# A change to a kernel

A Trainium2 kernel in raw Bass. Each change is traced through the code before it is run; then its result is given, and at the end why.

## The inputs

The reference program's inputs, by name, type and shape:

~~~text
x: float32 [64, 64, 128]
ctx_1024: float32 [64, 64, 128]
mask_BxS2_ik1: int32 [64, 64]
L0_attn_W_qkv: float32 [384, 128]
L0_attn_W_proj: float32 [128, 128]
L0_xattn_Wq: float32 [128, 128]
L0_xattn_bq: float32 [128]
L0_xattn_Wk: float32 [128, 128]
L0_xattn_bk: float32 [128]
L0_xattn_Wv: float32 [128, 128]
L0_xattn_bv: float32 [128]
L0_xattn_Wo: float32 [128, 128]
L0_xattn_bo: float32 [128]
L0_xattn_temperature: float32 [16, 1, 1]
L0_ffn_router_w: float32 [8, 128]
L0_ffn_router_b: float32 [8]
L0_ffn_gate_w: float32 [8, 512, 128]
L0_ffn_up_w: float32 [8, 512, 128]
L0_ffn_down_w: float32 [8, 128, 512]
L1_attn_Wq: float32 [128, 1024]
L1_attn_Wk: float32 [128, 1024]
L1_attn_Wv: float32 [128, 1024]
L1_attn_Wo: float32 [1024, 128]
L1_attn_bo: float32 [128]
L1_ffn_clip_x: float32 [1]
L1_ffn_clip_down: float32 [1]
L1_ffn_w_gate: float32 [352, 128]
L1_ffn_w_up: float32 [352, 128]
L1_ffn_w_down: float32 [128, 352]
~~~

## The kernel

This version passes the check below. Parts that the changes do not touch are left out, as marked.

~~~python
from contextlib import ExitStack
import numpy as np
import concourse.bass as bass
from concourse import mybir
P = 128
B, T, C = 64, 64, 128
NU = B * T // P
H = 16
D0 = C // H
EPS = 1e-5
NEG = -1e30
F32 = mybir.dt.float32
# ... lines 13 to 16 left out
AX = mybir.AxisListType
# ... lines 18 to 21 left out
    step(0, 0, prev=False, nxt=True)
# ... lines 23 to 27 left out
def run_blocks_far(eng, n_blocks, prologue, step, epilogue):
    prologue()
    step(0, 0, prev=False, nxt=2)
# ... lines 31 to 33 left out
    for blk in range(n_blocks - 3, n_blocks):
        step(blk, blk % 2, prev=True, nxt=min(2, n_blocks - 1 - blk))
    epilogue()
def wait_here(eng, sem, value, passed):
    eng.wait_ge(sem, value)
    eng.sem_inc(passed, 1)
def all_statistics(nc, dve, k, stats, mv, var_eps, stats_done, var_ready):
    for reads, write in ((k.X, lambda u: nc.vector.bn_stats(stats[:, u, :], k.X[:, u, :])),
# ... lines 42 to 45 left out
        dve.wait_ge(stats_done, 1 if reads is k.X else 2)
    nc.vector.tensor_scalar(var_eps[:], mv[:, :, 1], EPS, None, ALU.add).then_inc(var_ready, 1)
# ... lines 48 to 50 left out
def load_phase(nc, k):
    with ExitStack() as ctx:
# ... lines 53 to 58 left out
        def _(sp):
            for _, staged, name in narrowed:
                sp.dma_start(staged[:], k.d[name]).then_inc(staged_in, 16)
            sp.dma_start(k.ident[:], k.d["c_ident"]).then_inc(k.loaded, 16)
            sp.dma_start(k.ones_row[:], k.d["c_ones_row"]).then_inc(k.loaded, 16)
            sp.dma_start(k.X[:], k.d["x"].rearrange("(u r) t d -> (r t) u d", r=2)).then_inc(k.loaded, 16)
        @block.vector
        def _(dve):
            dve.wait_ge(staged_in, 16 * len(narrowed))
            for dst, staged, _ in narrowed:
                nc.vector.tensor_copy(dst[:], staged[:])
def narrow_attention_phase(nc, k, cross):
    UB = 4
    NB = NU // UB
# ... lines 73 to 84 stand in the diff
        def sb(name, shape, dt=F32):
            return ctx.enter_context(nc.sbuf_tensor(f"{n}_{name}", shape, dt))
        def ps(name, shape):
            return ctx.enter_context(nc.psum_tensor(f"{n}_{name}_ps", shape, F32))
        def sem(name):
# ... lines 90 to 108 stand in the diff
        var_eps = sb("var_eps", [P, UB])
        minus_half = sb("minus_half", [P, UB])
# ... lines 111 to 163 stand in the diff
        def ahead(blk, u, p, by):
            return (blk, u + by, p) if u + by < UB else (blk + 1, u + by - UB, 1 - p)
# ... lines 166 to 337 stand in the diff
            def evacuate_xT(nb):
                act.wait_ge(xnT_ps, nb + 1)
# ... lines 340 to 377 stand in the diff
                                     scale=1.0 if cross else float(D0) ** -0.5).then_inc(e_ready, 1)
            def evacuate_e(blk, u):
                n_ = blk * UB + u
                act.wait_ge(et_ps, n_ + 1)
                if later(blk, 1) or u >= 2:
# ... lines 383 to 414 stand in the diff
                for u in range(UB):
                    last = nc.vector.bn_stats(stats[:, u, :], k.X[:, nb * UB + u, :])
                last.then_inc(stats_done, 1)
                wait_here(dve, stats_done, nb * 2 + 1, passed)
# ... lines 419 to 422 left out
                nc.vector.tensor_scalar(var_eps[:], mv[:, :, 1], EPS, None, ALU.add).then_inc(var_ready, 1)
            def normalise(nb):
                dve.wait_ge(rstd_ready, nb + 1)
# ... lines 426 to 430 left out
                last.then_inc(xn_ready, 1)
            def subtract_max(blk, u):
                n_ = blk * UB + u
                dve.wait_ge(s_ps, n_ + 1)
                src = S_ps[u % 2][:].rearrange("p r (j t) -> p (r j) t", t=T)
                nc.vector.tensor_reduce(row_max[:, u % 2, :], src, AX.X, ALU.max).then_inc(max_done, 1)
                dve.wait_ge(max_done, n_ + 1)
# ... lines 438 to 465 stand in the diff
                dve.wait_ge(k.loaded, 3 * 16)
                statistics(0)
                normalise(0)
                dve.wait_ge(weights, 16 * N_WEIGHTS)
                if cross:
                    nc.vector.reciprocal(temp[:], temp[:]).then_inc(q_tables, 1)
# ... lines 472 to 500 stand in the diff
    F = 512
    FC = F // P
# ... lines 503 to 505 left out
        def sb(name, shape, dt=F32):
            return ctx.enter_context(nc.sbuf_tensor(f"m0_{name}", shape, dt))
# ... lines 508 to 517 left out
def router_phase(nc, k, LG, gate_w, up_w, down_w, w_loaded):
    UB = 4
    NB = NU // UB
    NE = 8
    d = k.d
    with ExitStack() as ctx:
        def sb(name, shape, dt=F32):
            return ctx.enter_context(nc.sbuf_tensor(f"r_{name}", shape, dt))
        def sem(name):
            return nc.alloc_semaphore(f"r_{name}")
# ... lines 528 to 532 left out
        minus_half = sb("minus_half", [P, NU])
        rstd = sb("rstd", [P, NU])
        xn = sb("xn", [P, 2, UB, C])
        xnT = sb("xnT", [P, 2, UB * P])
# ... lines 537 to 539 left out
        setup = sem("setup")
        stats_done = sem("stats_done")
        var_ready = sem("var_ready")
        rstd_ready = sem("rstd_ready")
        xn_ready = sem("xn_ready")
# ... lines 545 to 549 left out
        passed = sem("passed")
        block = ctx.enter_context(nc.Block())
        def later(blk, least):
            return not isinstance(blk, int) or blk >= least
# ... lines 554 to 560 left out
        def _(sp):
# ... lines 562 to 565 left out
            def body(blk, p):
                wait_here(sp, xn_ready, blk + 1, passed)
                rows = k.xn_rows[bass.ds(blk * (UB * P), UB * P), :].rearrange("(u t) c -> t u c", t=P)
                sp.dma_start(rows, xn[:, p]).then_inc(kept[p], 16)
# ... lines 570 to 573 left out
        def _(pool):
            nc.gpsimd.memset(minus_half[:], -0.5).then_inc(setup, 1)
            pool.wait_ge(setup, 1)
# ... lines 577 to 592 left out
            def transpose_x(blk, p):
                pe.wait_ge(xn_ready, blk + 1)
                if later(blk, 2):
                    pe.wait_ge(xnT_ready, blk - 1)
                for u in range(UB):
                    mm = nc.tensor.transpose(T_ps[p][:, u * P:(u + 1) * P], xn[:, p, u, :], k.ident[:])
                mm.then_inc(xnT_ps, 1)
# ... lines 600 to 609 left out
        def _(act):
            def evacuate_xT(blk, p):
                act.wait_ge(xnT_ps, blk + 1)
                if later(blk, 2):
                    act.wait_ge(l_ps, blk - 1)
                nc.scalar.activation(xnT[:, p, :], T_ps[p][:], ACT.Copy).then_inc(xnT_ready, 1)
# ... lines 616 to 642 left out
def plan_phase(nc, k, LG, experts, tokens):
# ... lines 644 to 648 left out
    with ExitStack() as ctx:
        def sb(name, shape, dt=F32):
            return ctx.enter_context(nc.sbuf_tensor(f"p_{name}", shape, dt))
        def sem(name):
            return nc.alloc_semaphore(f"p_{name}")
# ... lines 654 to 721 left out
        def _(dve):
# ... lines 723 to 747 left out
            src = 0
            reach = 1
            while reach < NU:
# ... lines 751 to 753 left out
                src, reach = 1 - src, reach * 2
# ... lines 755 to 800 left out
def expert_phase(nc, k, experts, tokens, gate_w, up_w, down_w, w_loaded, NT):
# ... lines 802 to 804 left out
    with ExitStack() as ctx:
        def sb(name, shape, dt=F32):
            return ctx.enter_context(nc.sbuf_tensor(f"e_{name}", shape, dt))
        def ps(name):
            return ctx.enter_context(nc.psum_tensor(f"e_{name}_ps", [P, 512], F32))
        def sem(name):
            return nc.alloc_semaphore(f"e_{name}")
# ... lines 812 to 819 left out
        G_ps = [ps(f"G{i}") for i in range(2)]
# ... lines 821 to 836 left out
        passed = sem("passed")
        block = ctx.enter_context(nc.Block())
        def later(t, least):
            return not isinstance(t, int) or t >= least
# ... lines 841 to 967 left out
def wide_attention_phase(nc, k):
    UB = 2
    NB = NU // UB
    BB = 2 * UB
    TOK = UB * P
    D1 = 64
    G = H // 4
# ... lines 975 to 978 left out
        def sb(name, shape, dt=F32):
            return ctx.enter_context(nc.sbuf_tensor(f"{n}_{name}", shape, dt))
        def ps(name, shape):
            return ctx.enter_context(nc.psum_tensor(f"{n}_{name}_ps", shape, F32))
        def sem(name):
            return nc.alloc_semaphore(f"{n}_{name}")
        where = sb("where", [P, 2, 2, UB], I32)
        expert_rows = sb("expert_rows", [P, 2, 2, UB, C])
        wq = sb("wq", [P, G, 2, P])
        wk = sb("wk", [P, G, 2, P])
        wv = sb("wv", [P, G, 4 * D1])
        wo = sb("wo", [P, G, 2, C])
        bo = sb("bo", [1, C])
        cos = sb("cos", [P, T])
        sin = sb("sin", [P, T])
        parity = sb("parity", [P, 2])
# ... lines 995 to 997 left out
        minus_half = sb("minus_half", [P, UB])
        rstd = sb("rstd", [P, UB])
        xn = sb("xn", [P, UB, C])
        xnT = sb("xnT", [P, 2, TOK])
# ... lines 1002 to 1006 left out
        KT = sb("KT", [P, 2, 2, TOK])
        V = sb("V", [P, 2, BB, 2, P])
        row_max = sb("row_max", [P, 2, BB])
        row_sum = sb("row_sum", [P, 2 * BB])
        rsum = sb("rsum", [P, 2, 2 * BB])
        E = sb("E", [P, 2, 512])
        ET = sb("ET", [P, 2, 512])
        OT = sb("OT", [P, 2, 2, TOK])
        Q_ps = ps("Q", [P, 512])
        K_ps = ps("K", [P, 512])
        V_ps = ps("V", [P, 512])
        S_ps = ps("S", [P, 512])
        ET_ps = ps("ET", [P, 512])
        PV_ps = ps("PV", [P, 2, 512])
        Y_ps = ps("Y", [P, 512])
        weights = sem("weights")
        setup = sem("setup")
# ... lines 1024 to 1028 left out
        rstd_ready = sem("rstd_ready")
        xn_ready = sem("xn_ready")
        xnT_ps = sem("xnT_ps")
        xnT_ready = sem("xnT_ready")
        q_ps = sem("q_ps")
        k_ps = sem("k_ps")
        v_ps = sem("v_ps")
# ... lines 1036 to 1041 left out
        v_ready = sem("v_ready")
        s_ps = sem("s_ps")
        max_done = sem("max_done")
        d_ready = sem("d_ready")
        e_ready = sem("e_ready")
        sum_done = sem("sum_done")
        rsum_ready = sem("rsum_ready")
        en_ready = sem("en_ready")
        et_ps = sem("et_ps")
        et_ready = sem("et_ready")
        pv_ps = sem("pv_ps")
        ot_ready = sem("ot_ready")
        y_ps = sem("y_ps")
        x_done = sem("x_done")
        passed = sem("passed")
        N_WEIGHTS = 8
# ... lines 1058 to 1060 left out
        def later(blk, least):
            return not isinstance(blk, int) or blk >= least
# ... lines 1063 to 1069 left out
            def power(nb):
                pool.wait_ge(var_ready, nb + 1)
                nc.gpsimd.tensor_tensor(rstd[:], var_eps[:], minus_half[:], ALU.pow).then_inc(rstd_ready, 1)
# ... lines 1073 to 1087 left out
            def normalise_e(blk, g):
                n_ = blk * G + g
                pool.wait_ge(rsum_ready, n_ + 1)
                e = E[:, g % 2, :].rearrange("p (r t) -> p r t", t=T)
                nc.gpsimd.tensor_tensor(e, e, rsum[:, g % 2, :].unsqueeze(2).broadcast_to([P, 2 * BB, T]), ALU.mult)\
                    .then_inc(en_ready, 1)
# ... lines 1094 to 1129 left out
            def transpose_x(nb, p):
                pe.wait_ge(xn_ready, nb + 1)
                if later(nb, 1):
                    pe.wait_ge(pq_ready, nb * G)
                for u in range(UB):
                    mm = nc.tensor.transpose(Q_ps[:, u * P:(u + 1) * P], xn[:, u, :], k.ident[:])
                mm.then_inc(xnT_ps, 1)
# ... lines 1137 to 1234 left out
            def evacuate_xT(nb, p):
                act.wait_ge(xnT_ps, nb + 1)
                if later(nb, 2):
                    act.wait_ge(v_ps, (nb - 1) * G)
                nc.scalar.activation(xnT[:, p, :], Q_ps[:, 0:TOK], ACT.Copy).then_inc(xnT_ready, 1)
# ... lines 1240 to 1428 left out
    UB = 4
    NB = NU // UB
    BB = 2 * UB
    TOK = UB * P
# ... lines 1433 to 1435 left out
        def sb(name, shape, dt=F32):
            return ctx.enter_context(nc.sbuf_tensor(f"{n}_{name}", shape, dt))
        def ps(name, shape):
            return ctx.enter_context(nc.psum_tensor(f"{n}_{name}_ps", shape, F32))
        def sem(name):
            return nc.alloc_semaphore(f"{n}_{name}")
        ctxT = sb("ctxT", [P, 2, TOK])
# ... lines 1443 to 1448 left out
        minus_half = sb("minus_half", [P, NU])
        rstd = sb("rstd", [P, NU])
        xn = sb("xn", [P, 2, UB, C])
        xnT = sb("xnT", [P, 2, TOK])
        row_max = sb("row_max", [P, 2, UB])
        row_sum = sb("row_sum", [P, UB])
        rsum = sb("rsum", [P, 2, UB])
        E = sb("E", [P, 2, UB, T])
        ET = sb("ET", [T, TOK])
        xT_ps = ps("xT", [P, 512])
        S_ps = [ps(f"S{i}", [P, 512]) for i in range(2)]
        ET_ps = ps("ET", [P, 512])
        PV_ps = ps("PV", [P, 512])
        loaded = sem("loaded")
        ctx_in = [sem("ctx_in0"), sem("ctx_in1")]
        setup = sem("setup")
        stats_done = sem("stats_done")
        var_ready = sem("var_ready")
        rstd_ready = sem("rstd_ready")
        xn_ready = sem("xn_ready")
        xnT_ps = sem("xnT_ps")
        xnT_ready = sem("xnT_ready")
        s_ps = sem("s_ps")
        pad_ready = sem("pad_ready")
        max_done = sem("max_done")
        sum_done = sem("sum_done")
        d_ready = sem("d_ready")
        e_ready = sem("e_ready")
        en_ready = sem("en_ready")
        et_ps = sem("et_ps")
        et_ready = sem("et_ready")
        pv_ps = sem("pv_ps")
        x_done = sem("x_done")
        passed = sem("passed")
        block = ctx.enter_context(nc.Block())
        def later(blk, least):
            return not isinstance(blk, int) or blk >= least
# ... lines 1486 to 1488 left out
            def load_ctx(nb, p):
                if later(nb, 2):
                    wait_here(sp, pv_ps, nb - 1, passed)
                sp.dma_start(ctxT[:, p, :], d["ctxT"][:, bass.ds(nb * TOK, TOK)]).then_inc(ctx_in[p], 16)
                sp.dma_start(ctxK[:, p, :, :], d["ctxK"][:, bass.ds(nb * BB, BB), :]).then_inc(ctx_in[p], 16)
# ... lines 1494 to 1507 left out
            def transpose_x(nb, p):
                pe.wait_ge(xn_ready, nb + 1)
                if later(nb, 1):
                    pe.wait_ge(xnT_ready, nb)
                for u in range(UB):
                    mm = nc.tensor.transpose(xT_ps[:, u * P:(u + 1) * P], xn[:, p, u, :], k.ident[:])
                mm.then_inc(xnT_ps, 1)
# ... lines 1515 to 1545 left out
            def prologue():
                transpose_x(0, 0)
                transpose_x(1, 1)
                pe.wait_ge(pad_ready, 1)
                scores(0, 0)
# ... lines 1551 to 1560 left out
            def evacuate_xT(nb, p):
                act.wait_ge(xnT_ps, nb + 1)
                if later(nb, 2):
                    act.wait_ge(s_ps, nb - 1)
                nc.scalar.activation(xnT[:, p, :], xT_ps[:], ACT.Copy).then_inc(xnT_ready, 1)
# ... lines 1566 to 1568 left out
            def prologue():
                evacuate_xT(0, 0)
                evacuate_xT(1, 1)
                exponentials(0, 0)
# ... lines 1573 to 1632 left out
def quantised_ffn_phase(nc, k):
    UB = 4
    NB = NU // UB
    TOK = UB * P
    I = k.d["L1_ffn_w_down"].shape[1]
    NC = (I + P - 1) // P
    ROWS = [min(P, I - c * P) for c in range(NC)]
    n = "q1"
    d = k.d
    with ExitStack() as ctx:
        def sb(name, shape, dt=F32):
            return ctx.enter_context(nc.sbuf_tensor(f"{n}_{name}", shape, dt))
        def ps(name, shape, dt=F32):
            return ctx.enter_context(nc.psum_tensor(f"{n}_{name}_ps", shape, dt))
        def sem(name):
            return nc.alloc_semaphore(f"{n}_{name}")
# ... lines 1649 to 1663 left out
        minus_half = sb("minus_half", [P, NU])
# ... lines 1665 to 1669 left out
        scale = sb("scale", [P, 2])
# ... lines 1671 to 1681 left out
        T_ps = ps("T", [P, 1024], BF16)
        G_ps = [ps(f"G{i}", [P, 512]) for i in range(2)]
# ... lines 1684 to 1686 left out
        setup = sem("setup")
        stats_done = sem("stats_done")
        var_ready = sem("var_ready")
        rstd_ready = sem("rstd_ready")
# ... lines 1691 to 1719 left out
        passed = sem("passed")
        out_d = k.out.rearrange("(u r) t d -> (r t) u d", r=2)
        block = ctx.enter_context(nc.Block())
        def later(blk, least):
            return not isinstance(blk, int) or blk >= least
# ... lines 1725 to 1811 left out
        def _(act):
# ... lines 1813 to 1823 left out
            def up(blk, p):
# ... lines 1825 to 1832 left out
                for c in range(NC):
# ... lines 1834 to 1838 left out
                    nc.scalar.activation(act_g[0:ROWS[c], r, :], G_ps[r][0:ROWS[c], :], ACT.Silu,
                                         scale=gu_scale[0:ROWS[c], c:c + 1]).then_inc(silu_ready, 1)
# ... lines 1841 to 1849 left out
        def _(dve):
# ... lines 1851 to 1954 left out
            def output(blk, p):
# ... lines 1956 to 1959 left out
                nc.vector.tensor_tensor(y3, D_ps[p][:].rearrange("p (u c) -> p u c", c=C),
                                        out_row[:].unsqueeze(1).broadcast_to([P, UB, C]), ALU.mult).then_inc(y_scaled, 1)
                dve.wait_ge(y_scaled, blk + 1)
                nc.vector.tensor_tensor(y3, y3, k.X[:, bass.ds(blk * UB, UB), :], ALU.add).then_inc(y_ready, 1)
# ... lines 1964 to 1974 left out
def decoder_kernel(nc, dram, out):
# ... lines 1976 to 1978 left out
    with ExitStack() as ctx:
        def sb(name, shape, dt=F32):
            return ctx.enter_context(nc.sbuf_tensor(name, shape, dt))
        k.X = sb("X", [P, NU, C])
        k.ident = sb("ident", [P, P])
        k.ones_row = sb("ones_row", [1, 512])
        k.causal_queries = sb("causal_queries", [P, P], BF16)
        k.causal_keys = sb("causal_keys", [P, 512], BF16)
# ... lines 1987 to 1990 left out
        k.xn_rows = nc.dram_tensor("xn_rows", (NU * P, C), F32, kind="Internal").ap()
# ... lines 1992 to 1994 left out
        run_phase(nc, narrow_attention_phase, k, cross=False)
        run_phase(nc, narrow_attention_phase, k, cross=True)
# ... lines 1997 to 2000 left out
def constants():
# ... lines 2002 to 2004 left out
    return {
# ... lines 2006 to 2008 left out
        "c_rank": np.tile(8.0 - np.arange(8, dtype=np.float32), (P, 1)),
        "c_tile_no": np.tile(np.arange(2 * NU + 8, dtype=np.float32), (P, 1)),
        "c_row_no": np.tile(np.arange(P, dtype=np.float32), (P, 1)),
        "c_token_no": (np.arange(NU)[None, None, :] * P + np.arange(P)[:, None, None]).astype(np.float32),
        "c_of_batch": (np.arange(P)[None, :] // T == np.arange(2)[:, None]).astype(np.float32),
        "c_ones_row": np.ones((1, 512), np.float32),
        "c_causal_queries": np.tile(np.eye(T), (2, 2)).astype(np.float32),
# ... lines 2016 to 2022 stand in the diff
def laid_out(inputs):
    a = {name: np.asarray(v) for name, v in inputs.items()}
    f = {"x": a["x"], "ctxT": a["ctx_1024"].reshape(B * T, C).T,
         "ctxK": a["ctx_1024"].transpose(1, 0, 2), "mask": a["mask_BxS2_ik1"].reshape(NU, 2, T).transpose(1, 0, 2).reshape(2, NU * T)}
    for n in ("w_gate", "w_up", "w_down"):
        f[f"L1_ffn_{n}"] = a[f"L1_ffn_{n}"]
    f["L1_ffn_clips"] = np.broadcast_to(np.stack([a["L1_ffn_clip_x"], a["L1_ffn_clip_down"]], 1), (P, 2))
    qkv = a["L0_attn_W_qkv"]
# ... lines 2031 to 2042 stand in the diff
    for n in ("gate_w", "up_w"):
        f[f"L0_ffn_{n}"] = a[f"L0_ffn_{n}"].transpose(2, 0, 1).reshape(C, -1)
    f["L0_ffn_down_w"] = a["L0_ffn_down_w"].reshape(8, C, 4, P).transpose(3, 0, 2, 1).reshape(P, -1)
    for n in "qk":
        f[f"L1_attn_w{n}"] = a[f"L1_attn_W{n}"].reshape(C, 4, 4, 32, 2).transpose(0, 1, 4, 2, 3).reshape(C, 4, 2, P)
# ... lines 2048 to 2064 left out
~~~

## The check

Each version is built for the chip and then run in the instruction-level simulator with its race detector on. The run must end, and the outputs must be finite and agree with the reference within bounds. A version can fail by a data race, a semaphore race, a deadlock, NaN or inf, wrong values, a read of memory that it has not written, or a refusal by the build. The simulator fills memory that was never written with NaN and refuses most reads of bytes that still belong to an earlier tile. The race detector takes semaphore waits and drains, with what follows from them, as order. Queue order serves between TensorE's matmuls and transposes, except in the row-tile case below; on another engine it does not order a compute instruction's write after an earlier compute instruction's read, whatever the distance. It also counts as data races, when nothing orders them, two engines on one PSUM bank and 32-partition quadrant, reads included; two matmuls from different row tiles of one tiling mode into one bank and quadrant; and two Pool instructions in which different Q7 cores both read or both write the same 16 partitions, the cores being counted from each operand's start partition. A wait on an engine's compute instruction covers its earlier compute instructions. Most reads of SBUF or PSUM bytes last written under another tensor's name are refused, padding included.

## Change 1, to the kernel above

~~~diff
--- before.py
+++ after.py
@@ -73,12 +73,9 @@
     BB = 2 * UB
     TOK = UB * P
     HALF = H // 2
-    PAIRS = HALF // 2
-    QUADS = H // 4
-    ROWS = 2 * H // 2
-    POOL_ROWS = 8
+    PAIRS = H // 2
     LAG = 2
-    QW = 2 * 2 * D0
+    VW = 2 * D0 + 2
     n = "x0" if cross else "a0"
     d = k.d
     with ExitStack() as ctx:
@@ -90,19 +87,17 @@
             return nc.alloc_semaphore(f"{n}_{name}")
         wq = sb("wq", [P, C])
         wk = sb("wk", [P, C])
-        wv = sb("wv", [P, C])
+        wv = sb("wv", [P, 2, C // 2])
         wo = sb("wo", [P, C])
-        wo_of = sb("wo_of", [P, 2, C])
-        parity = sb("parity", [P, 2])
         bq = sb("bq", [P, 1])
         bk = sb("bk", [P, 1])
-        bv = sb("bv", [1, C])
+        bv = sb("bv", [P, 1])
         bo = sb("bo", [1, C])
+        bias_row = sb("bias_row", [P, C])
         temp = sb("temp", [P, 1])
         qscale = sb("qscale", [P, 1])
+        qbias = sb("qbias", [P, 1])
         of_head = sb("of_head", [P, HALF])
-        q_factor = sb("q_factor", [P, HALF])
-        q_offset = sb("q_offset", [P, HALF])
         ctxT = sb("ctxT", [P, 2, TOK])
         stats = sb("stats", [P, UB, 6])
         mv = sb("mv", [P, UB, 2])
@@ -111,53 +106,57 @@
         rstd = sb("rstd", [P, UB])
         xn = sb("xn", [P, UB, C])
         xnT = sb("xnT", [P, TOK])
-        QX = sb("QX", [P, 2, BB, HALF * T])
-        KT = sb("KT", [P, 2, TOK])
-        V = sb("V", [P, 2, BB, QUADS * (P + QW)])
-        row_max = sb("row_max", [P, 2, ROWS])
-        E = sb("E", [P, 2, ROWS * T])
-        ET = sb("ET", [P, 2, ROWS * T])
-        row_sum = sb("row_sum", [P, ROWS])
-        rsum = sb("rsum", [P, 2, ROWS])
-        OT = sb("OT", [P, 2, 2, TOK])
+        QT = sb("QT", [P, 2, TOK])
+        KT = sb("KT", [P, TOK])
+        KX = sb("KX", [P, 2, BB, HALF * T])
+        VB = sb("VB", [P, 2, BB * PAIRS, VW])
+        row_max = sb("row_max", [P, 2, H])
+        E = sb("E", [P, 2, H * T])
+        ET = sb("ET", [P, 2, PAIRS * P])
+        rsum = sb("rsum", [P, H])
+        O = sb("O", [P, 2, UB, C])
+        OT = sb("OT", [P, TOK])
         S_ps = [ps(f"S{i}", [P, 2, 512]) for i in range(2)]
-        ET_ps = ps("ET", [P, 2 * 512])
+        ET_ps = ps("ET", [P, PAIRS * P])
         PV_ps = ps("PV", [P, 512])
         G_ps = ps("G", [P, 512])
         weights = sem("weights")
         ctx_in = [sem("ctx_in0"), sem("ctx_in1")]
-        setup = sem("setup")
-        wo_split = sem("wo_split")
+        half_set = sem("half_set")
+        v_zeroed = sem("v_zeroed")
+        v_framed = sem("v_framed")
         stats_done = sem("stats_done")
-        max_done = sem("max_done")
-        sum_done = sem("sum_done")
-        q_tables = sem("q_tables")
         var_ready = sem("var_ready")
         rstd_ready = sem("rstd_ready")
+        q_tables = sem("q_tables")
+        bias_ps = sem("bias_ps")
+        bias_ready = sem("bias_ready")
         xn_ready = sem("xn_ready")
+        x_biased = sem("x_biased")
         xnT_ps = sem("xnT_ps")
         xnT_ready = sem("xnT_ready")
+        k_ps = sem("k_ps")
         q_ps = sem("q_ps")
-        k_ps = sem("k_ps")
         v_ps = sem("v_ps")
-        qx_ready = sem("qx_ready")
         kT_ready = sem("kT_ready")
+        kx_ready = sem("kx_ready")
+        qT_ready = sem("qT_ready")
         v_ready = sem("v_ready")
         s_ps = sem("s_ps")
+        max_done = sem("max_done")
         d_ready = sem("d_ready")
         e_ready = sem("e_ready")
-        rsum_ready = sem("rsum_ready")
-        en_ready = sem("en_ready")
-        en_dve = sem("en_dve")
         et_ps = sem("et_ps")
         et_ready = sem("et_ready")
         pv_ps = sem("pv_ps")
-        ot_ready = sem("ot_ready")
+        rsum_ready = sem("rsum_ready")
+        o_ready = sem("o_ready")
+        oT_ps = sem("oT_ps")
+        oT_ready = sem("oT_ready")
         y_ps = sem("y_ps")
         x_done = sem("x_done")
         passed = sem("passed")
-        N_WEIGHTS = 11 if cross else 6
-        Q_TABLES = 4 if cross else 0
+        N_WEIGHTS = 10 if cross else 5
         block = ctx.enter_context(nc.Block())
         def later(number, least):
             return not isinstance(number, int) or number >= least
@@ -166,172 +165,190 @@
         @block.sync
         def _(sp):
             w = "L0_xattn_" if cross else "L0_attn_"
-            names = [(wq, w + "wqT"), (wk, w + "wkT"), (wv, w + "wvT"), (wo, w + "woT"), (of_head, "c_of_head"),
-                     (parity, "c_narrow_parity")]
+            names = [(wk, w + "wkT"), (wq, w + "wqT"), (of_head, "c_of_head"), (wo, w + "woT")]
             if cross:
                 names += [(t, w + name) for t, name in ((bq, "bq"), (bk, "bk"), (bv, "bv"), (bo, "bo"), (temp, "temp"))]
             for dst, name in names:
                 sp.dma_start(dst[:], d[name]).then_inc(weights, 16)
+            sp.dma_start(wv[:], d[w + "wvT"]).then_inc(weights, 16)
             def load_ctx(nb, p):
                 if cross:
                     sp.dma_start(ctxT[:, p, :], d["ctxT"][:, bass.ds(nb * TOK, TOK)]).then_inc(ctx_in[p], 16)
+            def prologue():
+                load_ctx(0, 0)
+                load_ctx(1, 1)
             def step(blk, p, prev, nxt):
-                if nxt and cross:
-                    if prev:
-                        wait_here(sp, v_ps, blk, passed)
-                    load_ctx(blk + 1, 1 - p)
-            run_blocks_far(sp, NB, lambda: load_ctx(0, 0), step, lambda: None)
+                if nxt == 2 and cross:
+                    wait_here(sp, v_ps, blk + 1, passed)
+                    load_ctx(blk + 2, p)
+            run_blocks_far(sp, NB, prologue, step, lambda: None)
         @block.gpsimd
         def _(pool):
             def power(nb):
                 pool.wait_ge(var_ready, nb + 1)
                 nc.gpsimd.tensor_tensor(rstd[:], var_eps[:], minus_half[:], ALU.pow).then_inc(rstd_ready, 1)
-            def normalise_e(blk, u):
-                pool.wait_ge(rsum_ready, blk * UB + u + 1)
-                e = E[:, u % 2, 0:POOL_ROWS * T].rearrange("p (r t) -> p r t", t=T)
-                r = rsum[:, u % 2, 0:POOL_ROWS].unsqueeze(2).broadcast_to([P, POOL_ROWS, T])
-                nc.gpsimd.tensor_tensor(e, e, r, ALU.mult).then_inc(en_ready, 1)
+            def spread_k(nb, p):
+                if later(nb, 2):
+                    pool.wait_ge(s_ps, (nb - 1) * UB)
+                wait_here(pool, kT_ready, nb + 1, passed)
+                src = KT[:].rearrange("c (b t) -> c b t", t=T)
+                for h in range(HALF):
+                    last = nc.gpsimd.tensor_scalar(KX[:, p, :, h * T:(h + 1) * T], src, of_head[:, h:h + 1], 1.0,
+                                                   ALU.mult, ALU.mult)
+                last.then_inc(kx_ready, 1)
+            def add_bias(blk):
+                if cross:
+                    pool.wait_ge(xn_ready, blk + 1)
+                    x = k.X[:, bass.ds(blk * UB, UB), :]
+                    nc.gpsimd.tensor_tensor(x, x, bias_row[:].unsqueeze(1).broadcast_to([P, UB, C]), ALU.add)\
+                        .then_inc(x_biased, 1)
             def prologue():
-                nc.gpsimd.memset(minus_half[:], -0.5).then_inc(setup, 1)
-                pool.wait_ge(setup, 1)
+                nc.gpsimd.memset(minus_half[:], -0.5).then_inc(half_set, 1)
+                pool.wait_ge(half_set, 1)
                 power(0)
-                pool.wait_ge(rstd_ready, 1)
-                nc.gpsimd.memset(V[:], 0.0).then_inc(setup, 1)
-                pool.wait_ge(setup, 2)
+                nc.gpsimd.memset(VB[:], 0.0).then_inc(v_zeroed, 1)
+                pool.wait_ge(v_zeroed, 1)
+                for r in range(2):
+                    one = VB[64 * r:64 * r + 64, :, :, 2 * D0 + r:2 * D0 + r + 1]
+                    nc.gpsimd.memset(one, 1.0).then_inc(v_framed, 1)
+                    pool.wait_ge(v_framed, r + 1)
+                pool.wait_ge(weights, 16 * N_WEIGHTS)
+                spread_k(0, 0)
                 power(1)
-                normalise_e(0, 0)
-                normalise_e(0, 1)
+                if cross:
+                    pool.wait_ge(bias_ready, 1)
             def step(blk, p, prev, nxt):
-                for u in range(UB):
-                    if u + LAG < UB or nxt:
-                        normalise_e(*ahead(blk, u, p, LAG)[:2])
-                    if u == 2 and nxt == 2:
-                        power(blk + 2)
+                if nxt == 2:
+                    power(blk + 2)
+                if nxt:
+                    spread_k(blk + 1, 1 - p)
+                add_bias(blk)
             run_blocks_far(pool, NB, prologue, step, lambda: None)
         @block.tensor
         def _(pe):
             def transpose_x(nb):
                 pe.wait_ge(xn_ready, nb + 1)
-                if later(nb, 1):
-                    pe.wait_ge(v_ready, nb)
                 for u in range(UB):
                     mm = nc.tensor.transpose(G_ps[:, u * P:(u + 1) * P], xn[:, u, :], k.ident[:])
                 mm.then_inc(xnT_ps, 1)
-            def project_q(nb):
+            def project_k(nb, p):
                 pe.wait_ge(xnT_ready, nb + 1)
-                nc.tensor.matmul(G_ps[:], wq[:], xnT[:], start=True, stop=True).then_inc(q_ps, 1)
-            def project_k(nb, p):
                 if cross:
                     pe.wait_ge(ctx_in[p], (nb // 2 + 1) * 16)
-                pe.wait_ge(qx_ready, nb + 1)
                 src = ctxT[:, p, :] if cross else xnT[:]
                 nc.tensor.matmul(G_ps[:], wk[:], src, start=True, stop=True).then_inc(k_ps, 1)
+            def project_q(nb):
+                pe.wait_ge(kT_ready, nb + 1)
+                nc.tensor.matmul(G_ps[:], wq[:], xnT[:], start=True, stop=True).then_inc(q_ps, 1)
             def project_v(nb, p):
-                pe.wait_ge(kT_ready, nb + 1)
-                for u in range(UB):
-                    src = ctxT[:, p, u * P:(u + 1) * P] if cross else xnT[:, u * P:(u + 1) * P]
-                    out = G_ps[:, u * P:(u + 1) * P]
-                    mm = nc.tensor.matmul(out, src, wv[:], start=True, stop=not cross)
-                    if cross:
-                        mm = nc.tensor.matmul(out, k.ones_row[0:1, 0:P], bv[:], start=False, stop=True)
+                pe.wait_ge(qT_ready, nb + 1)
+                for ub in range(BB):
+                    tok = slice(ub * T, (ub + 1) * T)
+                    src = ctxT[:, p, tok] if cross else xnT[:, tok]
+                    for r in range(2):
+                        mm = nc.tensor.matmul(G_ps[64 * r:64 * r + 64, ub * T:(ub + 1) * T], src, wv[:, r, :],
+                                              start=True, stop=True)
                 mm.then_inc(v_ps, 1)
-            def scores(blk, u, p, b):
+            def scores(blk, u, p):
                 n_ = blk * UB + u
-                if u == 0 and b == 0:
-                    pe.wait_ge(qx_ready, blk + 1)
-                    pe.wait_ge(kT_ready, blk + 1)
-                if b == 0 and (later(blk, 1) or u >= 2):
-                    pe.wait_ge(d_ready, n_ - 1)
+                if u == 0:
+                    pe.wait_ge(kx_ready, blk + 1)
+                    pe.wait_ge(qT_ready, blk + 1)
+                if later(blk, 1) or u >= 2:
+                    wait_here(pe, d_ready, n_ - 1, passed)
+                bank = S_ps[u % 2]
                 rows = [slice(64 * r, 64 * r + 64) for r in range(2)]
-                bank = [S_ps[u % 2][:, r, :] for r in range(2)]
-                if not cross and b == 0:
+                if not cross:
+                    for b in range(2):
+                        for r in range(2):
+                            nc.tensor.matmul(bank[rows[b], r, :], k.causal_queries[rows[r], 0:T], k.causal_keys[rows[r], :],
+                                             start=True, stop=False)
+                for b in range(2):
                     for r in range(2):
-                        nc.tensor.matmul(bank[r], k.causal_queries[rows[r], :], k.causal_keys[rows[r], :],
-                                         start=True, stop=False)
-                for j in range(PAIRS):
-                    for r in range(2):
-                        at = (b * PAIRS + j) * T
-                        token = (2 * u + b) * T
-                        mm = nc.tensor.matmul(bank[r][:, at:at + T],
-                                              QX[rows[r], p, 2 * u + b, 2 * j * T:2 * (j + 1) * T],
-                                              KT[rows[r], p, token:token + T], start=cross,
-                                              stop=cross or (b == 1 and j == PAIRS - 1))
-                if b == 1:
-                    mm.then_inc(s_ps, 1)
+                        at = 2 * u + b
+                        mm = nc.tensor.matmul(bank[rows[b], r, :], QT[rows[r], p, at * T:(at + 1) * T],
+                                              KX[rows[r], p, at, :], start=cross, stop=True)
+                mm.then_inc(s_ps, 1)
             def transpose_e(blk, u):
                 n_ = blk * UB + u
-                pe.wait_ge(en_ready, n_ + 1)
-                pe.wait_ge(en_dve, n_ + 1)
+                pe.wait_ge(e_ready, n_ + 1)
                 if later(n_, 1):
                     pe.wait_ge(et_ready, n_)
-                for b in range(2):
-                    for j in range(QUADS):
-                        at = (b * QUADS + j) * P
-                        src = (j // 2 * 2 + b) * 256 + j % 2 * P
-                        mm = nc.tensor.transpose(ET_ps[:, at:at + P], E[:, u % 2, src:src + P], k.ident[:])
+                for j in range(PAIRS):
+                    mm = nc.tensor.transpose(ET_ps[:, j * P:(j + 1) * P], E[:, u % 2, j * P:(j + 1) * P], k.ident[:])
                 mm.then_inc(et_ps, 1)
-            def weigh_values(blk, u, p, b):
+            def weigh_values(blk, u, p):
                 n_ = blk * UB + u
-                if b == 0:
-                    if u == 0:
-                        pe.wait_ge(v_ready, blk + 1)
-                    pe.wait_ge(et_ready, n_ + 1)
-                    if later(n_, 1):
-                        pe.wait_ge(ot_ready, n_)
-                for j in range(QUADS):
-                    at = b * QUADS + j
-                    mm = nc.tensor.matmul(PV_ps[:, b * P:(b + 1) * P], V[:, p, 2 * u + b, j * P:(j + 1) * P],
-                                          ET[:, u % 2, at * P:(at + 1) * P], start=(j == 0), stop=(j == QUADS - 1))
-                if b == 1:
-                    mm.then_inc(pv_ps, 1)
-            def project_o(blk, p):
-                pe.wait_ge(ot_ready, (blk + 1) * UB)
-                for u in range(UB):
-                    out = G_ps[:, u * P:(u + 1) * P]
-                    for h in range(2):
-                        mm = nc.tensor.matmul(out, OT[:, p, h, u * P:(u + 1) * P], wo_of[:, h, :], start=(h == 0),
-                                              stop=(h == 1 and not cross))
-                    if cross:
-                        mm = nc.tensor.matmul(out, k.ones_row[0:1, 0:P], bo[:], start=False, stop=True)
+                if u == 0:
+                    pe.wait_ge(v_ready, blk + 1)
+                pe.wait_ge(et_ready, n_ + 1)
+                if later(n_, 1):
+                    pe.wait_ge(o_ready, n_)
+                for j in range(PAIRS):
+                    for b in range(2):
+                        mm = nc.tensor.matmul(PV_ps[64 * b:64 * b + 64, j * VW:(j + 1) * VW],
+                                              ET[:, u % 2, j * P + b * T:j * P + (b + 1) * T],
+                                              VB[:, p, (2 * u + b) * PAIRS + j, :], start=True, stop=True)
+                mm.then_inc(pv_ps, 1)
+            def turn_o(blk, p):
+                pe.wait_ge(o_ready, (blk + 1) * UB)
+                for u in range(UB):
+                    mm = nc.tensor.transpose(G_ps[:, u * P:(u + 1) * P], O[:, p, u, :], k.ident[:])
+                mm.then_inc(oT_ps, 1)
+            def project_o(blk):
+                pe.wait_ge(oT_ready, blk + 1)
+                for u in range(UB):
+                    mm = nc.tensor.matmul(G_ps[:, u * P:(u + 1) * P], OT[:, u * P:(u + 1) * P], wo[:], start=True, stop=True)
                 mm.then_inc(y_ps, 1)
             def prologue():
                 pe.wait_ge(k.loaded, 3 * 16)
+                pe.wait_ge(weights, 16 * N_WEIGHTS)
+                if cross:
+                    nc.tensor.matmul(PV_ps[:, 0:C], bv[:, 0:1].broadcast_to([P, P]), wo[:], start=True, stop=False)
+                    nc.tensor.matmul(PV_ps[:, 0:C], k.ones_row[0:1, 0:P], bo[:], start=False, stop=True).then_inc(bias_ps, 1)
                 transpose_x(0)
-                pe.wait_ge(weights, 16 * N_WEIGHTS)
+                project_k(0, 0)
                 project_q(0)
-                project_k(0, 0)
                 project_v(0, 0)
                 for u in range(LAG):
-                    for b in range(2):
-                        scores(0, u, 0, b)
+                    scores(0, u, 0)
+                pe.wait_ge(v_ready, 1)
+                transpose_x(1)
+                project_k(1, 1)
                 transpose_e(0, 0)
-                pe.wait_ge(wo_split, 2)
+                if cross:
+                    pe.wait_ge(bias_ready, 1)
             def step(blk, p, prev, nxt):
                 for u in range(UB):
                     if u + LAG < UB or nxt:
-                        scores(*ahead(blk, u, p, LAG), 0)
-                    weigh_values(blk, u, p, 0)
-                    if u + LAG < UB or nxt:
-                        scores(*ahead(blk, u, p, LAG), 1)
-                    if u == 3 and prev:
-                        pe.wait_ge(x_done, blk)
+                        scores(*ahead(blk, u, p, LAG))
+                    if u == 0 and nxt:
+                        project_q(blk + 1)
+                    if u == 1 and prev:
+                        if nxt:
+                            pe.wait_ge(v_ready, blk + 2)
+                        else:
+                            pe.wait_ge(x_done, blk - 1)
+                        turn_o(blk - 1, 1 - p)
+                    if u == 3 and nxt == 2:
+                        if prev:
+                            pe.wait_ge(x_done, blk)
+                        else:
+                            pe.wait_ge(v_ready, blk + 2)
+                        transpose_x(blk + 2)
                     if u + 1 < UB or nxt:
                         transpose_e(*ahead(blk, u, p, 1)[:2])
+                    weigh_values(blk, u, p)
                     if u == 0 and nxt:
-                        transpose_x(blk + 1)
-                    if u == 1 and nxt:
-                        project_k(blk + 1, 1 - p)
-                    weigh_values(blk, u, p, 1)
-                    if u == 0 and nxt:
-                        project_q(blk + 1)
-                    if u == 1 and nxt:
                         project_v(blk + 1, 1 - p)
-                    if u == 2 and prev:
-                        if nxt:
-                            pe.wait_ge(v_ready, blk + 2)
-                        project_o(blk - 1, 1 - p)
+                    if u == 1 and prev:
+                        project_o(blk - 1)
+                    if u == 3 and nxt == 2:
+                        project_k(blk + 2, p)
             def epilogue():
-                project_o(NB - 1, (NB - 1) % 2)
+                pe.wait_ge(x_done, NB - 1)
+                turn_o(NB - 1, (NB - 1) % 2)
+                project_o(NB - 1)
             run_blocks_far(pe, NB, prologue, step, epilogue)
         @block.scalar
         def _(act):
@@ -340,38 +357,37 @@
                 if later(nb, 1):
                     act.wait_ge(v_ps, nb)
                 nc.scalar.activation(xnT[:], G_ps[:], ACT.Copy).then_inc(xnT_ready, 1)
-            def spread_q(nb, p):
+            def evacuate_k(nb):
+                act.wait_ge(k_ps, nb + 1)
+                if later(nb, 1):
+                    act.wait_ge(kx_ready, nb)
+                if cross:
+                    nc.scalar.activation(KT[:], G_ps[:], ACT.Identity, bias=bk[:, 0:1]).then_inc(kT_ready, 1)
+                else:
+                    nc.scalar.activation(KT[:], G_ps[:], ACT.Copy).then_inc(kT_ready, 1)
+            def evacuate_q(nb, p):
                 act.wait_ge(q_ps, nb + 1)
                 if later(nb, 2):
                     act.wait_ge(s_ps, (nb - 1) * UB)
-                src = G_ps[:].rearrange("c (b t) -> c b t", t=T)
-                for h in range(HALF):
-                    dst = QX[:, p, :, h * T:(h + 1) * T]
-                    if cross:
-                        last = nc.scalar.activation(dst, src, ACT.Identity, bias=q_offset[:, h:h + 1],
-                                                    scale=q_factor[:, h:h + 1])
-                    else:
-                        last = nc.scalar.activation(dst, src, ACT.Copy, scale=of_head[:, h:h + 1])
-                last.then_inc(qx_ready, 1)
-            def evacuate_k(nb, p):
-                act.wait_ge(k_ps, nb + 1)
-                if later(nb, 2):
-                    act.wait_ge(s_ps, (nb - 1) * UB)
                 if cross:
-                    nc.scalar.activation(KT[:, p, :], G_ps[:], ACT.Identity, bias=bk[:, 0:1]).then_inc(kT_ready, 1)
+                    nc.scalar.activation(QT[:, p, :], G_ps[:], ACT.Identity, bias=qbias[:, 0:1], scale=qscale[:, 0:1])\
+                        .then_inc(qT_ready, 1)
                 else:
-                    nc.scalar.activation(KT[:, p, :], G_ps[:], ACT.Copy).then_inc(kT_ready, 1)
+                    nc.scalar.activation(QT[:, p, :], G_ps[:], ACT.Copy).then_inc(qT_ready, 1)
             def evacuate_v(nb, p):
                 act.wait_ge(v_ps, nb + 1)
                 if later(nb, 2):
                     act.wait_ge(pv_ps, (nb - 1) * UB)
-                src = G_ps[:].rearrange("p (u j r e) -> p u j r e", u=UB, j=QUADS, r=2)
-                dst = V[:, p].rearrange("p (u r) (j e) -> p u r j e", r=2, j=QUADS)
                 for r in range(2):
-                    for j in range(2):
-                        last = nc.scalar.activation(dst[64 * j:64 * j + 64, :, r, :, 2 * D0 * j:2 * D0 * (j + 1)],
-                                                    src[64 * r:64 * r + 64, :, :, j, :], ACT.Copy)
+                    half = slice(64 * r, 64 * r + 64)
+                    last = nc.scalar.activation(VB[half, p, :, D0 * r:D0 * (r + 1)],
+                                                G_ps[half, :].rearrange("p (g e) -> p g e", e=D0), ACT.Copy)
                 last.then_inc(v_ready, 1)
+            def evacuate_oT(blk):
+                act.wait_ge(oT_ps, blk + 1)
+                if later(blk, 1):
+                    act.wait_ge(y_ps, blk)
+                nc.scalar.activation(OT[:], G_ps[:], ACT.Copy).then_inc(oT_ready, 1)
             def exponentials(blk, u):
                 act.wait_ge(d_ready, blk * UB + u + 1)
                 nc.scalar.activation(E[:, u % 2, :], E[:, u % 2, :], ACT.Exp,
@@ -383,32 +399,39 @@
                     act.wait_ge(pv_ps, n_ - 1)
                 nc.scalar.activation(ET[:, u % 2, :], ET_ps[:], ACT.Copy).then_inc(et_ready, 1)
             def prologue():
-                evacuate_xT(0)
                 act.wait_ge(weights, 16 * N_WEIGHTS)
                 if cross:
-                    act.wait_ge(q_tables, Q_TABLES)
-                spread_q(0, 0)
-                evacuate_k(0, 0)
-                act.wait_ge(setup, 2)
+                    act.wait_ge(bias_ps, 1)
+                    nc.scalar.activation(bias_row[:], PV_ps[:, 0:C], ACT.Copy).then_inc(bias_ready, 1)
+                evacuate_xT(0)
+                evacuate_k(0)
+                if cross:
+                    act.wait_ge(q_tables, 3)
+                evacuate_q(0, 0)
+                act.wait_ge(v_framed, 2)
                 evacuate_v(0, 0)
+                evacuate_xT(1)
+                evacuate_k(1)
                 for u in range(LAG):
                     exponentials(0, u)
                 evacuate_e(0, 0)
             def step(blk, p, prev, nxt):
                 for u in range(UB):
+                    if u == 0 and nxt:
+                        evacuate_q(blk + 1, 1 - p)
+                    if u == 1 and prev:
+                        evacuate_oT(blk - 1)
+                    if u == 3 and nxt == 2:
+                        evacuate_xT(blk + 2)
                     if u + 1 < UB or nxt:
                         evacuate_e(*ahead(blk, u, p, 1)[:2])
-                    if u == 0 and nxt:
-                        evacuate_xT(blk + 1)
-                    if u == 1 and nxt:
-                        evacuate_k(blk + 1, 1 - p)
                     if u + LAG < UB or nxt:
                         exponentials(*ahead(blk, u, p, LAG)[:2])
                     if u == 0 and nxt:
-                        spread_q(blk + 1, 1 - p)
-                    if u == 1 and nxt:
                         evacuate_v(blk + 1, 1 - p)
-            run_blocks_far(act, NB, prologue, step, lambda: None)
+                    if u == 3 and nxt == 2:
+                        evacuate_k(blk + 2)
+            run_blocks_far(act, NB, prologue, step, lambda: evacuate_oT(NB - 1))
         @block.vector
         def _(dve):
             def statistics(nb):
@@ -438,28 +461,24 @@
                 if later(blk, 1) or u >= 2:
                     dve.wait_ge(et_ps, n_ - 1)
                 nc.vector.tensor_tensor(E[:, u % 2, :].rearrange("p (j t) -> p j t", t=T), src,
-                                        row_max[:, u % 2, :].unsqueeze(2).broadcast_to([P, ROWS, T]),
+                                        row_max[:, u % 2, :].unsqueeze(2).broadcast_to([P, H, T]),
                                         ALU.subtract).then_inc(d_ready, 1)
-            def sums(blk, u):
+            def normalise_o(blk, u, p):
                 n_ = blk * UB + u
-                dve.wait_ge(e_ready, n_ + 1)
-                nc.vector.tensor_reduce(row_sum[:], E[:, u % 2, :].rearrange("p (r t) -> p r t", t=T), AX.X, ALU.add)\
-                    .then_inc(sum_done, 1)
-                dve.wait_ge(sum_done, n_ + 1)
-                if later(blk, 1) or u >= 2:
-                    dve.wait_ge(en_ready, n_ - 1)
-                nc.vector.reciprocal(rsum[:, u % 2, :], row_sum[:]).then_inc(rsum_ready, 1)
+                dve.wait_ge(pv_ps, n_ + 1)
+                pv = PV_ps[:, 0:PAIRS * VW].rearrange("p (j w) -> p j w", w=VW)
+                nc.vector.reciprocal(rsum[:].rearrange("p (j r) -> p j r", r=2), pv[:, :, 2 * D0:VW]).then_inc(rsum_ready, 1)
                 dve.wait_ge(rsum_ready, n_ + 1)
-                e = E[:, u % 2, POOL_ROWS * T:].rearrange("p (r t) -> p r t", t=T)
-                r = rsum[:, u % 2, POOL_ROWS:].unsqueeze(2).broadcast_to([P, ROWS - POOL_ROWS, T])
-                nc.vector.tensor_tensor(e, e, r, ALU.mult).then_inc(en_dve, 1)
-            def evacuate_o(blk, u, p):
-                dve.wait_ge(pv_ps, blk * UB + u + 1)
-                dst = OT[:, p, :, u * P:(u + 1) * P].rearrange("c h (b t) -> c b h t", b=2)
-                src = PV_ps[:, 0:2 * P].rearrange("c (b h t) -> c b h t", b=2, h=2)
-                nc.vector.tensor_copy(dst, src).then_inc(ot_ready, 1)
+                if u == 0 and later(blk, 2):
+                    dve.wait_ge(oT_ps, blk - 1)
+                nc.vector.tensor_tensor(O[:, p, u, :].rearrange("p (j r e) -> p j r e", j=PAIRS, r=2),
+                                        pv[:, :, 0:2 * D0].rearrange("p j (r e) -> p j r e", r=2),
+                                        rsum[:].rearrange("p (j r) -> p j r", r=2).unsqueeze(3)
+                                        .broadcast_to([P, PAIRS, 2, D0]), ALU.mult).then_inc(o_ready, 1)
             def add_residual(blk):
                 dve.wait_ge(y_ps, blk + 1)
+                if cross:
+                    dve.wait_ge(x_biased, blk + 1)
                 x = k.X[:, bass.ds(blk * UB, UB), :]
                 nc.vector.tensor_tensor(x, G_ps[:].rearrange("p (u c) -> p u c", u=UB), x, ALU.add).then_inc(x_done, 1)
             def prologue():
@@ -472,29 +491,22 @@
                     dve.wait_ge(q_tables, 1)
                     nc.vector.tensor_scalar(qscale[:], temp[:], float(D0) ** -0.5, None, ALU.mult).then_inc(q_tables, 1)
                     dve.wait_ge(q_tables, 2)
-                    nc.vector.tensor_scalar(q_factor[:], of_head[:], qscale[:, 0:1], None, ALU.mult).then_inc(q_tables, 1)
-                    dve.wait_ge(q_tables, 3)
-                    nc.vector.tensor_scalar(q_offset[:], q_factor[:], bq[:, 0:1], None, ALU.mult).then_inc(q_tables, 1)
-                for h in range(2):
-                    nc.vector.tensor_scalar(wo_of[:, h, :], wo[:], parity[:, h:h + 1], None, ALU.mult).then_inc(wo_split, 1)
+                    nc.vector.tensor_scalar(qbias[:], bq[:], qscale[:, 0:1], None, ALU.mult).then_inc(q_tables, 1)
                 statistics(1)
-                subtract_max(0, 0)
-                sums(0, 0)
-                subtract_max(0, 1)
-                sums(0, 1)
+                normalise(1)
+                for u in range(LAG):
+                    subtract_max(0, u)
             def step(blk, p, prev, nxt):
                 for u in range(UB):
-                    if u == 0 and nxt:
-                        normalise(blk + 1)
-                    if u == 3 and prev:
+                    if u == 2 and prev:
                         add_residual(blk - 1)
+                    if u == 2 and nxt == 2:
+                        normalise(blk + 2)
                     if u + LAG < UB or nxt:
                         subtract_max(*ahead(blk, u, p, LAG)[:2])
-                    evacuate_o(blk, u, p)
-                    if u + LAG < UB or nxt:
-                        sums(*ahead(blk, u, p, LAG)[:2])
-                    if u == 2 and nxt == 2:
+                    if u == 0 and nxt == 2:
                         statistics(blk + 2)
+                    normalise_o(blk, u, p)
             run_blocks_far(dve, NB, prologue, step, lambda: add_residual(NB - 1))
 def mixture_phases(nc, k):
     NE = 8
@@ -2016,7 +2028,6 @@
         "c_causal_keys": np.tile(np.where(t[None, :] > t[:, None], NEG, 0.0), (2, 8)).astype(np.float32),
         "c_cos": np.tile(np.cos(angle), (4, 1)).astype(np.float32),
         "c_sin": np.tile(np.sin(angle), (4, 1)).astype(np.float32),
-        "c_narrow_parity": (np.arange(P)[:, None] // D0 % 2 == np.arange(2)[None, :]).astype(np.float32),
         "c_of_head": (np.arange(P)[:, None] % 64 // D0 == np.arange(H // 2)[None, :]).astype(np.float32),
         "c_parity": (np.arange(P)[:, None] // 32 % 2 == np.arange(2)[None, :]).astype(np.float32),
     }
@@ -2031,12 +2042,13 @@
     for i, n in enumerate("qkv"):
         f[f"L0_attn_w{n}T"] = qkv[i * C:(i + 1) * C].T
         f[f"L0_xattn_w{n}T"] = a[f"L0_xattn_W{n}"].T
+    for n in ("L0_attn_wvT", "L0_xattn_wvT"):
+        f[n] = f[n].reshape(C, H // 2, 2, D0).transpose(0, 2, 1, 3).reshape(C, 2, C // 2)
     f["L0_attn_woT"] = a["L0_attn_W_proj"].T
     f["L0_xattn_woT"] = a["L0_xattn_Wo"].T
-    for n in ("bq", "bk"):
+    for n in ("bq", "bk", "bv"):
         f[f"L0_xattn_{n}"] = a[f"L0_xattn_{n}"].reshape(C, 1)
-    for n in ("bv", "bo"):
-        f[f"L0_xattn_{n}"] = a[f"L0_xattn_{n}"].reshape(1, C)
+    f["L0_xattn_bo"] = a["L0_xattn_bo"].reshape(1, C)
     f["L0_xattn_temp"] = np.repeat(a["L0_xattn_temperature"].reshape(H), D0).reshape(C, 1)
     f["L0_ffn_router_w"] = a["L0_ffn_router_w"].T
     f["L0_ffn_router_b"] = np.tile(a["L0_ffn_router_b"].reshape(1, 8), (1, 4))
~~~

### Trace

1. The diff, in order.
 - Constants: `PAIRS` becomes 8, `VW` = 18. `QUADS`, `ROWS`, `POOL_ROWS` and `QW` go.
 - Tensors: `wv` [P,2,64], `bv` [P,1], `bias_row`, `qbias`, `QT`, single `KT`, `KX`, `VB`, `O`, single `OT`, `rsum` [P,16]. `QX`, `V`, `wo_of` and `parity` go.
 - Semaphores: `half_set`, `v_zeroed`, `v_framed`, `bias_*`, `x_biased`, `kx_ready`, `qT_ready`, `o_ready`, `oT_*`.
 - SP: loads two blocks ahead.
 - Pool: spreads K, frames `VB`, adds the bias row.
 - PE: new scores, values, `turn_o` and `project_o`; new `G_ps` order.
 - ACT and DVE: matching evacuations; `normalise_o` replaces `sums`.
 - Host: `wvT` permuted, `bv` reshaped, `c_narrow_parity` dropped.

2. Space. PSUM: `S_ps` takes 4 banks, `ET_ps` (1024 fp32) 2, `PV_ps` 1 and `G_ps` 1, which is 8. SBUF: `KX` (32 KiB) matches the old `QX`, and `VB` is 9 KiB where `V` was 40 KiB, so the phase shrinks. `N_WEIGHTS`: four names plus `wv` is 5, plus five is 10; both agree.

3. Do the layouts still give attention? `scores` puts query t of batch b on partition 64b+t, and head 8r+h at r*512+h*64. `of_head` is c%64//8==h, so KX rows 64r.. at h hold head 8r+h. A `transpose_e` slice of 128 columns gives heads 2j and 2j+1 on partitions 64r+t. `VB[half, p, :, D0*r:D0*(r+1)]` holds head 2j+r there, as `wvT` is permuted to (r, j, e). Columns 16 and 17 hold ones on the matching half, so `pv[:, :, 2*D0:VW]` is the row sum of heads 2j and 2j+1. `O` is ordered (j r e), the order of `wo` rows. The bias bv·Wo + bo is added once, valid because normalised rows sum to one. The values agree.

4. Do row tiles meet in a bank? Scores and causal matmuls take rows `rows[r]` and write `bank[rows[b], r, :]`: bank r sees row tile r only. The causal matmul has `start=True` per bank and column half, so the later `start=cross` (False) adds onto set bits. Weighted values and `project_v` use K=128; their starts clear bits over a bank and its quadrants, not data, as the Trainium skill's PSUM page states, and nothing accumulates afterwards. The bias pair opens and closes on `PV_ps` before other use.

5. Is `G_ps` handed on safely? The PE order is T0 K0 Q0 V0, then `v_ready` 1, T1 K1. Step 0: Q1 (`kT_ready` 2), V1 (`qT_ready` 2), `v_ready` 2, T2, K2 (`xnT_ready` 3). Step 1: Q2, V2, `v_ready` 3, `turn_o(0)`, `project_o(0)` after `oT_ready` 1, then `x_done` 1, T3, K3. Step 6: Q7, V7, `v_ready` 8, `turn_o(5)`. Step 7: `x_done` 6, `turn_o(6)`; epilogue: `x_done` 7. Each write follows the last reader's signal.

6. Pool frames. The memset at partition 64 runs on cores counted from 64, while the full memset used cores 4 to 7 there. `pool.wait_ge(v_zeroed, 1)` separates them, and `v_framed` r+1 is waited after each frame, including before `spread_k`. ACT waits `v_framed` 2 before its first write. No Pool overlap remains.

7. Does the single `xn` survive `normalise(1)` moving to the prologue? Lines 426 to 430 are not printed. Without relying on them: `normalise(1)` waits `rstd_ready` 2; Pool issues `power(1)` after `spread_k(0,0)`, which waits `kT_ready` 1, itself behind T0. For `normalise(blk+2)`, DVE has already passed `subtract_max(blk,2)`, whose scores PE issues after T(blk+1). The order holds on printed lines.

8. Same-engine write after read on DVE: `reciprocal` of tile n+1 overwrites `rsum`, which tile n's multiply read. It waits `pv_ps` n+2, and PE's `weigh_values` for n+1 waits `o_ready` n+1, that multiply's completion. For `row_max`, `s_ps` n+1 lies behind `wait_here(pe, d_ready, n_ - 1, passed)`. `var_eps` and `stats` are reused only after `normalise` waited `rstd_ready` for the preceding block.

9. Buffer reuse. `KT`: `kx_ready` nb. `KX` and `QT`: `s_ps` (nb-1)*4. `VB`: `pv_ps` (nb-1)*4. `O`: `oT_ps` blk-1, at u=0. `OT`: `y_ps` blk. `xnT`: `v_ps` nb, after K and Q. `ctxT`: slot p reloaded after `v_ps` blk+1. `ET`: `pv_ps` n-1. Two loads can be in flight, but `ctx_in` has one semaphore per slot, so no wait is met by the other load.

10. Residual stream. Pool's `add_bias(blk)` writes X after `xn_ready` blk+1, so statistics and normalise of that block are done; DVE adds only after `x_biased` blk+1. `bias_row` is filled by ACT before `bias_ready`, which Pool waits for. PE also waits for it before overwriting `PV_ps`.

11. Is there a cycle? Prologue: Pool spreads K0 after ACT's `evacuate_k(0)`; DVE normalises block 1 after `power(1)`; PE issues T1 after both scores; ACT's `evacuate_k(1)` needs `kx_ready` 1. All lead forward. Middle step: ACT's `evacuate_v` follows `exponentials(blk,2)`, fed by DVE u=0. PE u=1 then has `v_ready` blk+2; ACT u=1 starts with `evacuate_oT`. DVE u=2 gets `y_ps` blk from PE u=1, and PE u=3 gets `x_done` blk and `xn_ready` blk+3 from DVE u=2. Pool's `power(blk+2)` needs only DVE u=0, so `kx_ready` blk+2 arrives before PE u=2 is stuck. No cycle appears.

12. Operands. `normalise_o` has one PSUM tensor input and `rsum` in SBUF, as the PSUM page of the Trainium skill requires. Pool touches SBUF only. The stride-0 stationary `bv[:, 0:1].broadcast_to([P, P])` is unusual; the Trainium skill does not say it is barred, and its later-dim steps are encoded as written. `qbias` waits `q_tables` 2, and ACT waits 3.

13. Weighing. No fault stands. The riskiest new access is the early overwrite of `xn` by `normalise(1)`, closed by Pool's `wait_here(pool, kT_ready, nb + 1, passed)` ahead of `power(1)`. Residual doubt lies in the broadcast stationary operand and the unprinted lines. The forecast is a pass.

Verdict before the run: it passes the check (chance of passing: 82 in 100).

### Result

The version passed the check. It also gave the right result on a Trainium2 chip.

## Why change 1 passed

A near version failed with a data race:

~~~text
RaceCondition: Serialization hazard (Pool instruction with Q7 core 0 writing SBUF partitions 64-79 then Pool instruction with Q7 core 4 writing SBUF partitions 64-79): the earlier instruction is Pool instruction #10 and engine Pool is only synchronized with Pool instructions through #8 when the current instruction issues; two Q7 cores both reading, or both writing, the same 16 SBUF partitions at the same time can corrupt data and hang the Pool engine (seen on trn2 hardware). Make the Pool engine wait for the earlier instruction's completion before it issues the current one.
Earlier instruction:
[cut]
~~~

From that version to this one:

~~~diff
--- before.py
+++ after.py
@@ -189,7 +189,7 @@
                 nc.gpsimd.tensor_tensor(rstd[:], var_eps[:], minus_half[:], ALU.pow).then_inc(rstd_ready, 1)
             def spread_k(nb, p):
-                wait_here(pool, kT_ready, nb + 1, passed)
                 if later(nb, 2):
                     pool.wait_ge(s_ps, (nb - 1) * UB)
+                wait_here(pool, kT_ready, nb + 1, passed)
                 src = KT[:].rearrange("c (b t) -> c b t", t=T)
                 for h in range(HALF):
@@ -212,4 +212,5 @@
                     one = VB[64 * r:64 * r + 64, :, :, 2 * D0 + r:2 * D0 + r + 1]
                     nc.gpsimd.memset(one, 1.0).then_inc(v_framed, 1)
+                    pool.wait_ge(v_framed, r + 1)
                 pool.wait_ge(weights, 16 * N_WEIGHTS)
                 spread_k(0, 0)
@@ -255,5 +256,5 @@
                     pe.wait_ge(qT_ready, blk + 1)
                 if later(blk, 1) or u >= 2:
-                    pe.wait_ge(d_ready, n_ - 1)
+                    wait_here(pe, d_ready, n_ - 1, passed)
                 bank = S_ps[u % 2]
                 rows = [slice(64 * r, 64 * r + 64) for r in range(2)]
~~~

The near version breaks in Pool's prologue. The code shows that `VB[64 * r:64 * r + 64, ...]` at r=1 starts at partition 64. Cores are counted from the operand's start, so core 0 writes 64-79. The next Pool compute, the first `tensor_scalar` of `spread_k(0, 0)`, writes `KX[:, p, ...]` from partition 0, where core 4 writes 64-79. The tensors differ, but the rule, which comes from the message, concerns two cores writing the same 16 partitions.

The near version lacked `pool.wait_ge(v_framed, r + 1)`. Its run reports core 0 then core 4 on 64-79, with #10 not yet covered and Pool synchronized only through #8. Likely #10 is the r=1 memset, #9 the r=0 memset and #8 the full `VB` memset covered by `v_zeroed`; the rest of the message is cut. The near version's `wait_here(pool, kT_ready, ...)` and the `weights` wait could not help: neither semaphore follows from the framing memset.

With the wait, `v_framed` 2 is reached before `spread_k`. The two frames themselves use cores 0 to 3 on disjoint halves. The full memset, which has core 4 on 64-79, is closed by `pool.wait_ge(v_zeroed, 1)`. The version passed on the simulator and on the chip.

The trace in hindsight. Step 6 decided it: it counted the cores "from 64", separated the full memset by `v_zeroed`, and named the `v_framed` wait "before `spread_k`", the very line the near version lacked. Step 13 placed the greatest risk in the early `xn` overwrite instead; that access is indeed closed through `kT_ready` 1 ahead of `power(1)`.

Recounted: 8 PSUM banks, `VB` 9 KiB against `V` 40 KiB, 5 and 10 weights.

Step 7 touched left-out `normalise` lines but argued from printed ones; step 8's `stats` reuse also leans on left-out statistics lines. The result settles step 12's doubt about the stride-0 stationary operand for this kernel, on simulator and chip.

To carry over. When a Pool instruction on an operand starting at partition 64 is added, map its cores from that start and check for a completion wait before the next Pool instruction that writes the same partitions from start 0, even into another tensor.
